# A change to a kernel

A Trainium2 kernel in Tile for eight cores. Each change is traced through the code before it is run; then its result is given, and at the end why.

## The inputs

From the reference program:

~~~python
kernel_name = 'mk_macaron_d1_jaxref_r4_257eb4'
_drawn_inputs = setup_float32
def setup_float32(seed: int=0):
    np.random.seed(seed)
    _w = jnp.asarray
    def _L0_attn_setup():
        import jax, jax.numpy as jnp
        import numpy as np
        MASK_VAL = -1000000000.0
        D_MODEL = 256
        N_HEADS = 16
        key = jax.random.key(0)
        ks = jax.random.split(key, 7)
        b, n, d = (2, 512, D_MODEL)
        def xavier(k, shape):
            fan_in, fan_out = (shape[1], shape[0])
            lim = float(np.sqrt(6.0 / (fan_in + fan_out)))
            return jax.random.uniform(k, shape, jnp.float32, -lim, lim)
        return {'x': jax.random.normal(ks[0], (b, n, d), jnp.float32), 'Wq': xavier(ks[1], (d, d)), 'bq': jnp.zeros((d,), jnp.float32), 'Wkv': xavier(ks[2], (2 * d, d)), 'bkv': jnp.zeros((2 * d,), jnp.float32), 'Wo': xavier(ks[3], (d, d)), 'bo': jnp.zeros((d,), jnp.float32)}
    _L0_attn_in = _L0_attn_setup()
    def _L0_ffn_setup():
        import jax, jax.numpy as jnp
        import numpy as np
        CAPACITY_FACTOR = 1.25
        key = jax.random.key(0)
        ks = jax.random.split(key, 6)
        B, S, H, E = (4, 1024, 256, 8)
        scale = 1.0 / np.sqrt(H)
        return {'tokens': jax.random.normal(ks[0], (B, S, H), dtype=jnp.float32), 'gate_w': jax.random.normal(ks[1], (E, H), dtype=jnp.float32) * scale, 'w1': jax.random.normal(ks[2], (E, H, H), dtype=jnp.float32) * scale, 'b1': jax.random.normal(ks[3], (E, H), dtype=jnp.float32) * 0.01, 'w2': jax.random.normal(ks[4], (E, H, H), dtype=jnp.float32) * scale, 'b2': jax.random.normal(ks[5], (E, H), dtype=jnp.float32) * 0.01}
    _L0_ffn_in = _L0_ffn_setup()
    _d = {'L0_attn_x': _L0_attn_in['x'], 'L0_attn_Wq': _L0_attn_in['Wq'], 'L0_attn_bq': _L0_attn_in['bq'], 'L0_attn_Wkv': _L0_attn_in['Wkv'], 'L0_attn_bkv': _L0_attn_in['bkv'], 'L0_attn_Wo': _L0_attn_in['Wo'], 'L0_attn_bo': _L0_attn_in['bo'], 'L0_ffn_gate_w': _L0_ffn_in['gate_w'], 'L0_ffn_w1': _L0_ffn_in['w1'], 'L0_ffn_b1': _L0_ffn_in['b1'], 'L0_ffn_w2': _L0_ffn_in['w2'], 'L0_ffn_b2': _L0_ffn_in['b2']}
    _x0 = _d['L0_attn_x']
    _d['L0_attn_x'] = jax.random.normal(jax.random.fold_in(jax.random.key(0), 1), (8, 1024, 256), dtype=_x0.dtype)
    del _x0
    return _d
def setup_float32(seed=0):
    import zlib
    import numpy as np
    out = dict(_drawn_inputs(seed))
    spreads = {'L0_attn_bq': (0.0, 0.8), 'L0_attn_bkv': (0.0, 0.1), 'L0_attn_bo': (0.0, 0.1)}
    factors = {}
    for name, (base, spread) in spreads.items():
        noise = np.random.default_rng([zlib.crc32(name.encode()), seed]).standard_normal(out[name].shape)
        drawn = base * np.exp(spread * noise) if base else spread * noise
        out[name] = jnp.asarray(drawn.astype(out[name].dtype))
    for name, factor in factors.items():
        out[name] = (out[name] * factor).astype(out[name].dtype)
    return out
def setup_inputs():
    return {k: jnp.asarray(v).astype(jnp.bfloat16) for k, v in setup_float32(0).items()}
~~~

## The kernel

This version passes the check below.

~~~python
from concourse import mybir, bass
from concourse.masks import make_identity
BF = mybir.dt.bfloat16
F32 = mybir.dt.float32
I32 = mybir.dt.int32
AF = mybir.ActivationFunctionType
ALU = mybir.AluOpType
AX = mybir.AxisListType
RANKS = [list(range(8))]
EPS = 1e-5
CAP = 1280.0
def input_shard_spec():
    return {"L0_attn_x": (("core_a", "core_b", "hbm"), None, None)}
class K:
    pass
CHUNKS = [[0, 1], [2, 3], [4, 5], [6, 7]]
CH = {t: (c, i) for c, ts in enumerate(CHUNKS) for i, t in enumerate(ts)}
def load_all(k):
    nc, c = k.nc, k.const
    ins = k.ins
    k.xs = [c.tile([128, len(ts), 256], BF, name=f"xs{i}") for i, ts in enumerate(CHUNKS)]
    k.wq = c.tile([128, 2, 256], BF, name="wq")
    k.wk = c.tile([128, 2, 256], BF, name="wk")
    k.wv = c.tile([128, 2, 256], BF, name="wv")
    k.wo = c.tile([128, 2, 256], BF, name="wo")
    k.gate = c.tile([8, 256], BF, name="gate")
    k.brow = c.tile([1, 4, 256], BF, name="brow")
    warm = c.tile([1, 2], F32, name="warm")
    nc.vector.memset(warm[:], 0.0)
    k.wkv_in = ins["L0_attn_Wkv"][:, :].rearrange("(o p) i -> p o i", p=128)
    nc.scalar.dma_start(out=k.wq[:], in_=ins["L0_attn_Wq"][:, :].rearrange("(o p) i -> p o i", p=128))
    load_x(k, 0)
    nc.sync.dma_start(out=k.wk[:], in_=k.wkv_in[:, 0:2])
    nc.scalar.dma_start(out=k.brow[:, 0, :], in_=ins["L0_attn_bq"][None, :])
    nc.sync.dma_start(out=k.brow[:, 1:3, :], in_=ins["L0_attn_bkv"][None, :].rearrange("o (a d) -> o a d", a=2))
    nc.scalar.activation(warm[:], warm[:], AF.Exp)
    load_x(k, 1)
    nc.sync.dma_start(out=k.wv[:], in_=k.wkv_in[:, 2:4])
    load_x(k, 2)
    nc.sync.dma_start(out=k.wo[:], in_=ins["L0_attn_Wo"][:, :].rearrange("(o p) i -> p o i", p=128))
    load_x(k, 3)
    nc.sync.dma_start(out=k.gate[:], in_=ins["L0_ffn_gate_w"][:, :])
    nc.sync.dma_start(out=k.brow[:, 3, :], in_=ins["L0_attn_bo"][None, :])
def load_x(k, c):
    a, b = 128 * CHUNKS[c][0], 128 * CHUNKS[c][-1] + 128
    k.nc.sync.dma_start(out=k.xs[c][:], in_=k.ins["L0_attn_x"][0, a:b, :].rearrange("(t p) d -> p t d", p=128))
def constants(k):
    nc, c = k.nc, k.const
    k.zer = c.tile([128, 512], BF, name="zer")
    nc.vector.memset(k.zer[:], 0.0)
    k.ident = c.tile([128, 128], BF, name="ident")
    make_identity(nc, k.ident[:])
    k.hsel = c.tile([128, 8], BF, name="hsel")
    nc.gpsimd.memset(k.hsel[:], 1.0)
    nc.gpsimd.affine_select(out=k.hsel[:], in_=k.hsel[:], compare_op=ALU.is_ge, fill=0.0, base=0, pattern=[[-16, 8]], channel_multiplier=1)
    nc.gpsimd.affine_select(out=k.hsel[:], in_=k.hsel[:], compare_op=ALU.is_ge, fill=0.0, base=15, pattern=[[16, 8]], channel_multiplier=-1)
    k.mhalf = c.tile([128, 2], F32, name="mhalf")
    nc.vector.memset(k.mhalf[:], -0.5)
    k.ones = c.tile([128, 256], BF, name="ones")
    nc.vector.memset(k.ones[:], 1.0)
    k.fail = c.tile([128, 4], BF, name="fail")
    nc.vector.memset(k.fail[:], 0.0)
    k.cm1 = c.tile([128, 8], F32, name="cm1")
    k.cm2 = c.tile([128, 8], F32, name="cm2")
    nc.vector.memset(k.cm1[:], 0.0)
    nc.vector.memset(k.cm2[:], 0.0)
    k.rstd = {}
    k.l1s = c.tile([128, 8, 8], F32, name="l1s")
    for n, w in (("wqT", 256), ("wkT", 256), ("wvT", 256), ("woT", 264), ("wgl", 8)):
        setattr(k, n, c.tile([128, 2, w], BF, name=n))
def masks(k):
    nc, c = k.nc, k.const
    k.mask = c.tile([128, 2, 64], BF, name="mask")
    nc.gpsimd.memset(k.mask[:], 1.0)
    for p0 in (0, 64):
        nc.gpsimd.affine_select(out=k.mask[p0:p0 + 64], in_=k.mask[p0:p0 + 64],
                                compare_op=ALU.is_ge, fill=0.0, base=0, pattern=[[0, 2], [1, 64]], channel_multiplier=-1)
def diag_tiles(k):
    k.pd = [k.pq.tile([128, 4, 256], BF, name=f"pd{i}") for i in range(8)]
    for p in k.pd:
        k.nc.gpsimd.memset(p[:, :, 0:64], 0.0)
def v_consts(k, i):
    nc = k.nc
    ts = CHUNKS[i]
    v = named(k, [128, len(ts), 16, 17], f"v{i}")
    nc.gpsimd.memset(v[:, :, :, 16], 1.0)
    for h in range(2):
        vz = named(k, [128, len(ts), 8, 2, 17], f"vz{i}{h}")
        nc.gpsimd.memset(vz[64:128, :, :, 0, :], 0.0)
        nc.gpsimd.memset(vz[0:64, :, :, 1, :], 0.0)
def norm_weights(k):
    k.hsel2 = k.const.tile([128, 8], BF, name="hsel2")
    k.nc.gpsimd.tensor_scalar(out=k.hsel2[:], in0=k.hsel[:], scalar1=10.25, scalar2=None, op0=ALU.mult)
def block_mask(k):
    nc, c = k.nc, k.const
    k.bm = c.tile([128, 8, 128], BF, name="bm")
    nc.vector.tensor_copy(k.bm[:], k.hsel[:].unsqueeze(2).to_broadcast([128, 8, 128]))
def named(k, shape, name):
    if name not in k.names:
        k.names[name] = k.const.tile(shape, BF, name=name)
    return k.names[name]
def psA(k, shape=None, dtype=F32):
    return psS(k, (128, 2, 512 if dtype == F32 else 1024), dtype)[:, 0, :]
def psB(k, dtype=F32):
    return k.pB.tile([128, 512 if dtype == F32 else 1024], dtype, name="B", tag="B")
def psC(k):
    return k.pC.tile([128, 512], F32, name="C", tag="C")
def psS(k, shape=(128, 2, 512), dtype=F32):
    return k.pS.tile(list(shape), dtype, name="S", tag="S")
def weights_T(k, src, dst, ps):
    nc = k.nc
    for db in range(2):
        for ob in range(2):
            nc.tensor.transpose(ps[:, db * 256 + ob * 128: db * 256 + ob * 128 + 128], src[:, ob, db * 128:db * 128 + 128], k.ident[:])
    nc.scalar.copy(dst[:].rearrange("p d o -> p (d o)"), ps[:, 0:512])
def weights_rest(k):
    nc, c = k.nc, k.const
    gf = c.tile([8, 256], F32, name="gf")
    gm = c.tile([8, 1], F32, name="gm")
    nc.vector.tensor_reduce(out=gm[:], in_=k.gate[:], op=ALU.add, axis=AX.X)
    nc.vector.tensor_scalar(out=gm[:], in0=gm[:], scalar1=1.0 / 256.0, scalar2=None, op0=ALU.mult)
    nc.vector.tensor_scalar(out=gf[:], in0=k.gate[:], scalar1=gm[:, 0:1], scalar2=None, op0=ALU.subtract)
    ghl = c.tile([8, 2, 256], BF, name="ghl")
    nc.vector.tensor_copy(ghl[:, 0, :], gf[:])
    nc.vector.tensor_sub(ghl[:, 1, :], gf[:], ghl[:, 0, :])
    k.ghl = ghl
def weights_gate(k):
    nc, c, ghl = k.nc, k.const, k.ghl
    pg = psB(k, BF)
    for i in range(2):
        for db in range(2):
            nc.tensor.transpose(pg[:, (i * 2 + db) * 8:(i * 2 + db) * 8 + 8], ghl[:, i, db * 128:db * 128 + 128], k.ident[0:8, 0:8])
    k.gT = c.tile([128, 2, 2, 8], BF, name="gT")
    nc.vector.tensor_copy(k.gT[:].rearrange("p a b e -> p (a b e)"), pg[:, 0:32])
def weights_out_T(k):
    ps = psB(k, BF)
    for fb in range(2):
        for ob in range(2):
            k.nc.tensor.transpose(ps[:, fb * 256 + ob * 128: fb * 256 + ob * 128 + 128],
                                  k.wo[:, ob, fb * 128:fb * 128 + 128], k.ident[:])
    return ps
def weights_out2(k):
    nc, c = k.nc, k.const
    pw = psB(k)
    for fb in range(2):
        n = 0
        for ob in range(2):
            for i in range(2):
                nc.tensor.matmul(pw[:, fb * 8:fb * 8 + 8], k.wo[:, ob, fb * 128:fb * 128 + 128], k.gT[:, i, ob, :],
                                 start=(n == 0), stop=(n == 3))
                n += 1
    for i in range(2):
        for b in range(2):
            nc.tensor.matmul(pw[:, 16 + i * 2 + b:17 + i * 2 + b], k.brow[:, 2 + i, b * 128:b * 128 + 128], k.ones[0:1, 0:1],
                             start=True, stop=True)
    wgf = c.tile([128, 2, 8], F32, name="wgf")
    bcol = k.bcol = c.tile([128, 4], BF, name="bcol")
    nc.vector.tensor_copy(wgf[:].rearrange("p a e -> p (a e)"), pw[:, 0:16])
    nc.vector.tensor_copy(bcol[:], pw[:, 16:20])
    nc.vector.tensor_copy(k.woT[:, :, 256:264], wgf[:])
    nc.vector.tensor_sub(k.wgl[:], wgf[:], k.woT[:, :, 256:264])
def weights_out3(k):
    nc, c = k.nc, k.const
    bcol = k.bcol
    pc = psB(k)
    nc.tensor.matmul(pc[0:1, 0:256], k.ones[0:1, 0:1], k.brow[:, 3, :], start=True, stop=False)
    nc.tensor.matmul(pc[0:1, 256:264], bcol[:, 2:3], k.gT[:, 0, 0, :], start=False, stop=False)
    nc.tensor.matmul(pc[0:1, 256:264], bcol[:, 3:4], k.gT[:, 0, 1, :], start=False, stop=False)
    nc.tensor.matmul(pc[0:1, 256:264], bcol[:, 2:3], k.gT[:, 1, 0, :], start=False, stop=False)
    nc.tensor.matmul(pc[0:1, 256:264], bcol[:, 3:4], k.gT[:, 1, 1, :], start=False, stop=False)
    for fb in range(2):
        nc.tensor.matmul(pc[0:1, 256:264], bcol[:, fb:fb + 1], k.wgl[:, fb, :], start=False, stop=False)
        nc.tensor.matmul(pc[0:1, 0:264], bcol[:, fb:fb + 1], k.woT[:, fb, :], start=False, stop=(fb == 1))
    cf = c.tile([1, 264], F32, name="cf")
    k.crow = c.tile([1, 2, 264], BF, name="crow")
    nc.vector.tensor_copy(cf[:], pc[0:1, 0:264])
    nc.gpsimd.tensor_copy(k.crow[:, 0, :], cf[:])
    nc.gpsimd.tensor_tensor(out=k.crow[:, 1, :], in0=cf[:], in1=k.crow[:, 0, :], op=ALU.subtract)
def weights_out4(k):
    nc, c = k.nc, k.const
    pb = psB(k)
    nc.tensor.matmul(pb[:, 0:264], k.ones[0:1, 0:128], k.crow[:, 0, :], start=True, stop=False)
    nc.tensor.matmul(pb[:, 0:264], k.ones[0:1, 0:128], k.crow[:, 1, :], start=False, stop=True)
    k.cb = c.tile([128, 264], F32, name="cb")
    nc.vector.tensor_copy(k.cb[:], pb[:, 0:264])
def ln_stats(k, c):
    nc, w = k.nc, k.work
    n = len(CHUNKS[c])
    xs = k.xs[c]
    mv = k.const.tile([128, n, 2], F32, name=f"mv{c}")
    ve = k.const.tile([128, n], F32, name=f"ve{c}")
    st = w.tile([128, n, 6], F32, name="st")
    for t in range(n):
        nc.vector.bn_stats(out=st[:, t, :], in_=xs[:, t, :])
    for t in range(n):
        nc.vector.bn_aggr(out=mv[:, t, :], in_=st[:, t, :])
    nc.vector.tensor_scalar(out=ve[:], in0=mv[:, :, 1], scalar1=EPS, scalar2=None, op0=ALU.add)
    rstd = k.const.tile([128, n], F32, name=f"rstd{c}")
    k.rstd[c] = rstd
    nc.gpsimd.tensor_tensor(out=rstd[:], in0=ve[:], in1=k.mhalf[:, 0:n], op=ALU.pow)
    k.mv[c], k.ve[c] = mv, ve
def ln_apply(k, c, eng=None):
    n = len(CHUNKS[c])
    xs, mv = k.xs[c], k.mv[c]
    xn = k.const.tile([128, n, 256], BF, name=f"xn{c}")
    for t in range(n):
        (eng or k.nc.vector).tensor_scalar(out=xn[:, t, :], in0=xs[:, t, :], scalar1=mv[:, t, 0:1], scalar2=k.rstd[c][:, t:t + 1],
                                           op0=ALU.subtract, op1=ALU.mult)
    k.xn[c] = xn
def xn_transpose_mm(k, c, px):
    n = len(CHUNKS[c])
    for t in range(n):
        for db in range(2):
            k.nc.tensor.transpose(px[:, db * 128 * n + t * 128:db * 128 * n + t * 128 + 128], k.xn[c][:, t, db * 128:db * 128 + 128], k.ident[:])
def xn_copy(k, c, px, act=False):
    n = len(CHUNKS[c])
    xT = k.const.tile([128, 2, 128 * n], BF, name=f"xT{c}")
    (k.nc.scalar.copy if act else k.nc.vector.tensor_copy)(xT[:], px[:, 0:256 * n].rearrange("p (d n) -> p d n", d=2))
    k.xT[c] = xT
def xn_transpose(k, c, px):
    xn_transpose_mm(k, c, px)
    xn_copy(k, c, px)
def qk_bias(k, c, which, ps):
    m = 128 * len(CHUNKS[c])
    for g in range(2):
        k.nc.tensor.matmul(ps[:, g * m:g * m + m], k.brow[:, which, 128 * g:128 * g + 128], k.ones[0:1, 0:m],
                           start=(g == 0), stop=False, skip_group_check=True)
def qk_mm(k, c, which, ps, bias=False):
    m = 128 * len(CHUNKS[c])
    wT = (k.wqT, k.wkT)[which]
    for g in range(2):
        for db in range(2):
            k.nc.tensor.matmul(ps[:, g * m:g * m + m], wT[:, db, 128 * g:128 * g + 128], k.xT[c][:, db, :], start=(not bias and db == 0),
                               stop=(db == 1), skip_group_check=True)
def bias_cols(k, ps):
    for i in range(4):
        k.nc.tensor.matmul(ps[:, i:i + 1], k.brow[:, i // 2, 128 * (i % 2):128 * (i % 2) + 128], k.ones[0:1, 0:1], start=True, stop=True)
    k.bqk = k.const.tile([128, 4], F32, name="bqk")
    k.nc.vector.tensor_copy(k.bqk[:], ps[:, 0:4])
def qk_evac(k, c, which, ps, act=False):
    m = 128 * len(CHUNKS[c])
    dst = named(k, [128, 2, m], f"{'qk'[which]}T{c}")
    (k.qT, k.kT)[which][c] = dst
    src = ps[:, 0:2 * m].rearrange("p (g n) -> p g n", g=2)
    if act:
        k.nc.scalar.copy(dst[:], src)
    else:
        k.nc.vector.tensor_tensor(out=dst[:], in0=src, in1=k.bqk[:, 2 * which:2 * which + 2].unsqueeze(2).to_broadcast([128, 2, m]), op=ALU.add)
def qk_part(k, c, which, ps):
    qk_mm(k, c, which, ps)
    qk_evac(k, c, which, ps)
def qb_piece(k, t, g, eng):
    c, i = CH[t]
    qb = named(k, [128, 2, 8, 128], f"qB{t}")
    eng.tensor_tensor(out=qb[:, g], in0=k.qT[c][:, g, 128 * i:128 * i + 128].unsqueeze(1).to_broadcast([128, 8, 128]),
                      in1=k.bm[:], op=ALU.mult)
    k.qB[t] = qb
def make_qb(k, t, mask, engs):
    c, i = CH[t]
    qb = named(k, [128, 2, 8, 128], f"qB{t}")
    for g in range(2):
        engs[g].tensor_tensor(out=qb[:, g], in0=k.qT[c][:, g, 128 * i:128 * i + 128].unsqueeze(1).to_broadcast([128, 8, 128]),
                              in1=mask[:], op=ALU.mult)
    k.qB[t] = qb
def v_mm(k, c, t, ps):
    for db in range(2):
        k.nc.tensor.matmul(ps[:, 0:256], k.xT[c][:, db, t * 128:t * 128 + 128], k.wvT[:, db, :], start=(db == 0), stop=(db == 1))
def v_tile(k, c, t):
    ps = psB(k)
    v_mm(k, c, t, ps)
    v_evac(k, c, t, ps)
def v_evac(k, c, t, ps, act=False):
    nc = k.nc
    n = len(CHUNKS[c])
    v = named(k, [128, n, 16, 17], f"v{c}")
    k.v[c] = v
    (nc.scalar.copy if act else nc.vector.tensor_copy)(v[:, t, :, 0:16], ps[:, 0:256].rearrange("p (h j) -> p h j", j=16))
    z0, z1 = [named(k, [128, n, 8, 2, 17], f"vz{c}{h}") for h in range(2)]
    k.vz[c] = (z0, z1)
    nc.gpsimd.tensor_copy(z0[0:64, t, :, 0, :], v[0:64, t, 0:16:2, :])
    nc.gpsimd.tensor_copy(z1[64:128, t, :, 1, :], v[64:128, t, 1:16:2, :])
    nc.sync.dma_start(out=z0[64:128, t, :, 1, :], in_=v[0:64, t, 1:16:2, :])
    nc.sync.dma_start(out=z1[0:64, t, :, 0, :], in_=v[64:128, t, 0:16:2, :])
def gate1(k, c):
    nc, w = k.nc, k.work
    xT = k.xT[c]
    ps = psB(k)
    ts = CHUNKS[c]
    std = w.tile([128, 2], F32, name="std")
    nc.vector.tensor_mul(std[:, 0:len(ts)], k.ve[c][:], k.rstd[c][:])
    for t in range(len(ts)):
        m = 0
        for db in range(2):
            for i in range(2):
                nc.tensor.matmul(ps[:, 8 * t:8 * t + 8], xT[:, db, t * 128:t * 128 + 128], k.gT[:, i, db, :],
                                 start=(m == 0), stop=(m == 3))
                m += 1
    lg = w.tile([128, 2, 8], F32, name="lg")
    nc.vector.tensor_copy(lg[:].rearrange("p t e -> p (t e)"), ps[:, 0:16])
    m8 = w.tile([128, 2, 8], F32, name="m8")
    for t in range(2):
        nc.vector.max(out=m8[:, t, :], in_=lg[:, t, :])
    for t in range(2):
        nc.vector.tensor_scalar(out=k.l1s[:, ts[t], :], in0=lg[:, t, :], scalar1=std[:, t:t + 1], scalar2=None, op0=ALU.mult)
        nc.vector.scalar_tensor_tensor(out=k.cm1[:], in0=lg[:, t, :], scalar=m8[:, t, 1:2], in1=k.cm1[:], op0=ALU.is_ge, op1=ALU.add)
def keep_warm(k, ps, n):
    for _ in range(n):
        k.nc.tensor.matmul(ps, k.zer[:, 0:128], k.zer[:, 0:ps.shape[1]], start=True, stop=True)
def make_sets():
    sets = []
    for t in range(8):
        kinds = [("full", kt) for kt in range(t)]
        kinds.insert((0, 1, 1, 2, 3, 4, 5, 3)[t], ("diag", t))
        if t == 7:
            sets += [(t, kind, g, kt) for g in range(2) for kind, kt in kinds]
        else:
            sets += [(t, kind, g, kt) for kind, kt in kinds for g in range(2)]
    return sets
def scores_mm(k, t, kind, g, kt, S=None):
    nc = k.nc
    if S is None:
        S = psS(k)
    c, i = CH[kt]
    ks = k.kT[c][:, g, 128 * i:128 * i + 128]
    if kind == "full":
        for b in range(2):
            nc.tensor.matmul(S[:, b, :], ks, k.qB[t][:, g, 4 * b:4 * b + 4].rearrange("p h n -> p (h n)"), start=True, stop=True)
        return S
    qv = k.qB[t][:, g].rearrange("p (b a s) n -> p b a s n", a=2, s=2)
    Sv = S[:].rearrange("p b (a n) -> p b a n", a=2)
    for b in range(2):
        for h in range(2):
            for s in range(2):
                a0, a1 = (128, 256) if h == 0 else (64, 128)
                nc.tensor.matmul(Sv[64 * s:64 * s + 64, b, :, a0:a1], ks[:, 64 * h:64 * h + 64], qv[:, b, :, s, 64 * h:128],
                                 start=True, stop=True)
    return S
def scores_exp(k, t, kind, g, kt, S):
    nc = k.nc
    if kind == "full":
        P = k.pp.tile([128, 2, 512], BF, name="P", tag="P")
        o, i = P[:], S[:]
    else:
        P = k.pd[(2 * t + g) % 8]
        o, i = P[:, :, 64:256], S[:].rearrange("p b (a n) -> p (b a) n", a=2)[:, :, 64:256]
    nc.scalar.activation(o, i, AF.Exp, scale=k.scale.get(t, 0.25))
    return P
def diag_mask(k, P):
    pv = P[:, :, 64:192]
    k.nc.vector.tensor_tensor(out=pv, in0=pv, in1=k.mask[:].rearrange("p a n -> p (a n)").unsqueeze(1).to_broadcast([128, 4, 128]),
                              op=ALU.mult)
def get_acc(k, t):
    if t not in k.acc:
        k.acc[t] = psC(k)
    return k.acc[t]
def emit_pv(k, t, kind, g, kt, P):
    nc = k.nc
    fresh = t not in k.acc
    acc = get_acc(k, t)
    c, i = CH[kt]
    v = k.v[c][:, i]
    def mm(out, lhsT, rhs, start=False):
        nc.tensor.matmul(out, lhsT, rhs, start=start, stop=False, skip_group_check=True)
    if kind == "full":
        for j in range(8):
            h = 8 * g + j
            mm(acc[:, 17 * h:17 * h + 17], P[:, j // 4, 128 * (j % 4):128 * (j % 4) + 128], v[:, h, :], start=(fresh and j == 0))
    else:
        z0, z1 = [z[:, i] for z in k.vz[c]]
        for j in range(4):
            q = 4 * g + j
            for h in range(2):
                mm(acc[:, 34 * q:34 * q + 34], P[:, j, 128 - 128 * h:256 - 128 * h],
                   (z0, z1)[h][:, q].rearrange("p s j -> p (s j)"), start=(fresh and h == j == 0))
def finish_norm(k, t, acc=None, gs=(0, 1)):
    nc, w = k.nc, k.work
    if acc is None:
        acc = k.acc.pop(t) if 1 in gs else k.acc[t]
    a, b = 8 * gs[0], 8 * gs[-1] + 8
    av = acc[:, 0:272].rearrange("p (h j) -> p h j", h=16)
    rs = w.tile([128, 16], F32, name="rs")
    nc.vector.reciprocal(rs[:, a:b], av[:, a:b, 16])
    on = named(k, [128, 256], f"on{t}")
    nc.vector.tensor_tensor(out=on[:, 16 * a:16 * b].rearrange("p (h j) -> p h j", j=16), in0=av[:, a:b, 0:16],
                            in1=rs[:, a:b].unsqueeze(2).to_broadcast([128, b - a, 16]), op=ALU.mult)
    k.on[t] = on
def norm_mm(k, c, sq, ps):
    nc = k.nc
    m = 0
    for i in range(2):
        for which in range(2):
            for g in range(2):
                nc.tensor.matmul(ps[:, 8 * m:8 * m + 8], sq[:, which, g, 128 * i:128 * i + 128], (k.hsel, k.hsel2)[which][:],
                                 start=True, stop=True)
                m += 1
    junk = k.work.tile([128, 64], BF, name="junk")
    nc.vector.tensor_scalar(out=junk[:], in0=ps[:, 0:64], scalar1=1024.0, scalar2=None, op0=ALU.is_gt, op1=ALU.max,
                            accum_out=k.fail[:, c:c + 1])
def norm_scale(k, c, ps, one):
    nc = k.nc
    for i in range(c + 1):
        nc.tensor.matmul(ps[:, 64:65], k.ones[:, 0:128], k.fail[:, i:i + 1], start=(i == 0), stop=(i == c))
    s = k.const.tile([128, 1], F32, name=f"scale{c}")
    nc.vector.tensor_scalar(out=s[:], in0=ps[:, 64:65], scalar1=0.0, scalar2=one, op0=ALU.is_le, op1=ALU.mult)
    return s
def scale_q(k, c, ps):
    s = norm_scale(k, c, ps, 1.0)
    k.nc.vector.tensor_scalar(out=k.qT[c][:], in0=k.qT[c][:], scalar1=s[:, 0:1], scalar2=None, op0=ALU.mult)
def squares(k, c):
    sq = k.work.tile([128, 2, 2, 256], BF, name="sq")
    for which, src in enumerate((k.qT[c], k.kT[c])):
        k.nc.vector.tensor_tensor(out=sq[:, which], in0=src[:], in1=src[:], op=ALU.mult)
    return sq
def flag_exchange(k):
    nc, w, cc = k.nc, k.work, k.cc
    cat = w.tile([128, 16], BF, name="cat")
    anyf = w.tile([128, 1], F32, name="anyf")
    nc.vector.tensor_reduce(out=anyf[:], in_=k.fail[:], op=ALU.max, axis=AX.X)
    nc.vector.scalar_tensor_tensor(out=cat[:, 0:8], in0=anyf[:].to_broadcast([128, 8]), scalar=-32768.0, in1=k.cm1[:],
                                   op0=ALU.mult, op1=ALU.add)
    nc.vector.tensor_copy(cat[:, 8:16], k.cm2[:])
    ps = psB(k)
    nc.tensor.matmul(ps[:, 0:16], k.ones[:, 0:128], cat[:], start=True, stop=True)
    mine = w.tile([128, 16], F32, name="mine")
    nc.vector.tensor_copy(mine[:], ps[:, 0:16])
    inc = cc.remote_dma_broadcast_einops(k.call[:], mine[:], remote_sem=cc.sems[8], repeat="R p f -> S p R f")
    cc.wait_inc(cc.sems[8], inc, acquire=[k.call[:]])
def flag_value(k):
    nc, w = k.nc, k.work
    k.tot = k.const.tile([1, 16], F32, name="tot")
    k.le = k.const.tile([1, 2, 8], I32, name="le")
    k.fi = k.const.tile([1, 4], I32, name="fi")
    nc.vector.tensor_reduce(out=k.tot[:], in_=k.call[0:1].rearrange("p r e -> p e r"), op=ALU.add, axis=AX.X)
    nc.vector.tensor_scalar(out=k.le[:].rearrange("p a e -> p (a e)"), in0=k.tot[:], scalar1=CAP, scalar2=None, op0=ALU.is_le)
    nc.vector.tensor_reduce(out=k.fi[:, 0:1], in_=k.le[:].rearrange("p a e -> p (a e)"), op=ALU.max, axis=AX.X)
    nc.vector.tensor_reduce(out=k.fi[:, 1:2], in_=k.le[:, 0, :], op=ALU.max, axis=AX.X)
    return nc.values_load(k.fi[0:1, 0:1])
def slow_path(k):
    nc, tc, ins = k.nc, k.tc, k.ins
    with tc.sbuf_pool(name="sc", bufs=1) as sc, tc.sbuf_pool(name="sw", bufs=1) as sw:
        k.sc, k.sw = sc, sw
        k.identf = sc.tile([128, 128], F32, name="identf")
        nc.gpsimd.tensor_copy(k.identf[:], k.ident[:])
        slow_weights(k)
        x = k.x = sc.tile([128, 8, 256], F32, name="x0")
        k.xTb = sc.tile([128, 2, 1024], BF, name="xTb")
        for t in range(8):
            nc.gpsimd.tensor_copy(x[:, t, :], k.xo[t][:])
        hard = nc.values_load(k.fi[0:1, 1:2], min_val=0, max_val=1)
        with tc.If(hard > 0):
            for t in range(8):
                c, i = CH[t]
                nc.gpsimd.tensor_copy(x[:, t, :], k.xs[c][:, i, :])
        with tc.For_i(0, 2, hint_engines=()) as layer:
            with tc.If(layer + hard > 0):
                slow_moe(k)
            with tc.If(hard > layer):
                slow_attention(k)
        xf = sc.tile([128, 8 * 256], BF, name="xf")
        nc.gpsimd.tensor_copy(xf[:], x[:].rearrange("p t d -> p (t d)"))
        with tc.collective(replica_groups=RANKS, shared_outs=[b[:] for b in k.ball], sems=8) as cc:
            for t in range(8):
                ball = k.ball[t]
                inc = cc.remote_dma_broadcast_einops(ball[:], xf[:, 256 * t:256 * t + 256], remote_sem=cc.sems[t],
                                                     repeat="R p f -> S p R f")
                cc.wait_inc(cc.sems[t], inc, acquire=[ball[:]])
                nc.sync.dma_start(out=k.out[:, t * 128:t * 128 + 128, :].rearrange("r p d -> p r d"), in_=ball[:])
def slow_weights(k):
    nc, sc, sw, ins = k.nc, k.sc, k.sw, k.ins
    b1 = sc.tile([8, 256], BF, name="b1")
    nc.sync.dma_start(out=b1[:], in_=ins["L0_ffn_b1"][:, :])
    pg = psA(k, (128, 1024), BF)
    for db in range(2):
        nc.tensor.transpose(pg[:, 8 * db:8 * db + 8], b1[:, db * 128:db * 128 + 128], k.ident[0:8, 0:8])
    k.b1T = sc.tile([128, 2, 8], F32, name="b1T")
    nc.vector.tensor_copy(k.b1T[:].rearrange("p a e -> p (a e)"), pg[:, 0:16])
    k.gTf = sc.tile([128, 2, 8], F32, name="gTf")
    nc.gpsimd.tensor_tensor(out=k.gTf[:], in0=k.gT[:, 0], in1=k.gT[:, 1], op=ALU.add)
def slow_ln(k, xt):
    nc, sw = k.nc, k.sw
    st = sw.tile([128, 6], F32, name="sst")
    mv = sw.tile([128, 2], F32, name="smv")
    rs = sw.tile([128, 2], F32, name="srs")
    xn = sw.tile([128, 256], F32, name="sxn")
    nc.vector.bn_stats(out=st[:], in_=xt)
    nc.vector.bn_aggr(out=mv[:], in_=st[:])
    nc.vector.tensor_scalar(out=rs[:, 0:1], in0=mv[:, 1:2], scalar1=EPS, scalar2=None, op0=ALU.add)
    nc.gpsimd.tensor_tensor(out=rs[:, 1:2], in0=rs[:, 0:1], in1=k.mhalf[:, 0:1], op=ALU.pow)
    nc.vector.tensor_scalar(out=xn[:], in0=xt, scalar1=mv[:, 0:1], scalar2=rs[:, 1:2], op0=ALU.subtract, op1=ALU.mult)
    ps = psA(k)
    for db in range(2):
        nc.tensor.transpose(ps[:, db * 128:db * 128 + 128], xn[:, db * 128:db * 128 + 128], k.identf[:])
    return ps[:, 0:256].rearrange("p (d n) -> p d n", d=2)
def tile_of(x, t):
    return x[:, bass.ds(t, 1), :].rearrange("p o d -> p (o d)")
def slow_moe(k):
    nc, tc, sc, sw, x = k.nc, k.tc, k.sc, k.sw, k.x
    pr = sc.tile([128, 8, 8], F32, name="pr")
    cm = sc.tile([128, 8], F32, name="scm")
    nc.gpsimd.memset(cm[:], 0.0)
    with tc.For_i(0, 8, iteration_sync="reg_based") as t:
        src = slow_ln(k, tile_of(x, t))
        xf = sw.tile([128, 2, 128], F32, name="xTf")
        nc.vector.tensor_copy(xf[:], src)
        nc.gpsimd.tensor_copy(k.xTb[:, :, bass.ds(t * 128, 128)], xf[:])
        ps = psA(k)
        for db in range(2):
            nc.tensor.matmul(ps[:, 0:8], xf[:, db, :], k.gTf[:, db, :], start=(db == 0), stop=(db == 1))
        lg = sw.tile([128, 8], F32, name="slg")
        m8 = sw.tile([128, 8], F32, name="sm8")
        ex = sw.tile([128, 8], F32, name="sex")
        s = sw.tile([128, 4], F32, name="ssum")
        nc.vector.tensor_copy(lg[:], ps[:, 0:8])
        nc.vector.max(out=m8[:], in_=lg[:])
        nc.vector.tensor_scalar(out=s[:, 0:1], in0=m8[:, 0:1], scalar1=-1.0, scalar2=None, op0=ALU.mult)
        nc.scalar.activation(ex[:], lg[:], AF.Exp, bias=s[:, 0:1])
        nc.vector.tensor_reduce(out=s[:, 1:2], in_=ex[:], op=ALU.add, axis=AX.X)
        nc.vector.reciprocal(s[:, 2:3], s[:, 1:2])
        nc.vector.tensor_scalar(out=s[:, 3:4], in0=s[:, 2:3], scalar1=0.5, scalar2=None, op0=ALU.mult)
        top = sw.tile([128, 8], F32, name="stop")
        nc.vector.tensor_scalar(out=top[:], in0=lg[:], scalar1=m8[:, 1:2], scalar2=None, op0=ALU.is_ge)
        nc.vector.tensor_add(cm[:], cm[:], top[:])
        nc.vector.scalar_tensor_tensor(out=tile_of(pr, t), in0=ex[:], scalar=s[:, 3:4], in1=top[:], op0=ALU.mult, op1=ALU.mult)
    cb = sw.tile([128, 8], BF, name="scb")
    nc.vector.tensor_copy(cb[:], cm[:])
    ps = psA(k)
    nc.tensor.matmul(ps[:, 0:8], k.ones[:, 0:128], cb[:], start=True, stop=True)
    mine = sc.tile([128, 8], F32, name="smine")
    every = sc.tile([128, 8, 8], F32, name="every")
    nc.vector.tensor_copy(mine[:], ps[:, 0:8])
    with tc.collective(replica_groups=RANKS, shared_outs=[every[:]], sems=1) as cc:
        inc = cc.remote_dma_broadcast_einops(every[:], mine[:], remote_sem=cc.sems[0], repeat="R p f -> S p R f")
        cc.wait_inc(cc.sems[0], inc, acquire=[every[:]])
    keep = sc.tile([128, 8], F32, name="skeep")
    nc.vector.tensor_reduce(out=keep[:], in_=every[:].rearrange("p r e -> p e r"), op=ALU.add, axis=AX.X)
    nc.vector.tensor_scalar(out=keep[:], in0=keep[:], scalar1=CAP, scalar2=None, op0=ALU.is_le)
    nc.vector.tensor_tensor(out=pr[:], in0=pr[:], in1=keep[:].unsqueeze(1).to_broadcast([128, 8, 8]), op=ALU.mult)
    kept = sc.tile([1, 8], I32, name="skept")
    nc.vector.tensor_copy(kept[:], keep[0:1, :])
    with tc.For_i(0, 8, hint_engines=()) as e:
        on = nc.values_load(kept[0:1, bass.ds(e, 1)], min_val=0, max_val=1)
        with tc.If(on > 0):
            slow_expert(k, pr, e)
def slow_expert(k, pr, e):
    nc, sw, x = k.nc, k.sw, k.x
    wT = sw.tile([128, 2, 2, 256], BF, name="wT")
    for layer, name in enumerate(("L0_ffn_w1", "L0_ffn_w2")):
        raw = sw.tile([128, 2, 256], BF, name=f"raw{layer}")
        nc.sync.dma_start(out=raw[:], in_=k.ins[name][bass.ds(e, 1)].rearrange("a (o p) i -> p (a o) i", p=128))
        ps = psA(k, (128, 1024), BF)
        for ib in range(2):
            for ob in range(2):
                nc.tensor.transpose(ps[:, ib * 256 + ob * 128:ib * 256 + ob * 128 + 128], raw[:, ob, ib * 128:ib * 128 + 128], k.ident[:])
        nc.vector.tensor_copy(wT[:, layer], ps[:, 0:512].rearrange("p (i o) -> p i o", i=2))
    b2 = sw.tile([128, 256], BF, name="b2")
    nc.sync.dma_start(out=b2[:], in_=k.ins["L0_ffn_b2"][bass.ds(e, 1), :].to_broadcast([128, 256]))
    bb = sw.tile([128, 8, 256], F32, name="bb")
    nc.gpsimd.tensor_tensor(out=bb[:], in0=b2[:].unsqueeze(1).to_broadcast([128, 8, 256]),
                            in1=pr[:, :, bass.ds(e, 1)].to_broadcast([128, 8, 256]), op=ALU.mult)
    nc.gpsimd.tensor_tensor(out=x[:], in0=x[:], in1=bb[:], op=ALU.add)
    for half in range(2):
        hT = sw.tile([128, 2, 512], BF, name="hT")
        for fb in range(2):
            ps = psA(k)
            for db in range(2):
                nc.tensor.matmul(ps[:], wT[:, 0, db, fb * 128:fb * 128 + 128], k.xTb[:, db, half * 512:half * 512 + 512],
                                 start=(db == 0), stop=(db == 1))
            hb = sw.tile([128, 512], F32, name="hb")
            u = sw.tile([128, 512], F32, name="hu")
            nc.vector.tensor_scalar(out=hb[:], in0=ps[:], scalar1=k.b1T[:, fb, bass.ds(e, 1)], scalar2=None, op0=ALU.add)
            nc.vector.tensor_scalar(out=u[:], in0=hb[:], scalar1=-1.0, scalar2=80.0, op0=ALU.mult, op1=ALU.min)
            nc.scalar.activation(u[:], u[:], AF.Exp)
            nc.vector.tensor_scalar(out=u[:], in0=u[:], scalar1=1.0, scalar2=None, op0=ALU.add)
            nc.vector.reciprocal(u[:], u[:])
            nc.vector.tensor_tensor(out=hT[:, fb, :], in0=hb[:], in1=u[:], op=ALU.mult)
        for i in range(4):
            t = 4 * half + i
            ps = psA(k)
            for fb in range(2):
                nc.tensor.matmul(ps[:, 0:256], hT[:, fb, i * 128:i * 128 + 128], wT[:, 1, fb, :], start=(fb == 0), stop=(fb == 1))
            nc.vector.scalar_tensor_tensor(out=x[:, t, :], in0=ps[:, 0:256], scalar=pr[:, t, bass.ds(e, 1)], in1=x[:, t, :],
                                           op0=ALU.mult, op1=ALU.add)
def slow_attention(k):
    nc, tc, sc, sw, x = k.nc, k.tc, k.sc, k.sw, k.x
    big = sc.tile([128, 1920], BF, name="big")
    nc.gpsimd.memset(big[:], 0.0)
    nc.gpsimd.affine_select(out=big[:], in_=big[:], compare_op=ALU.is_ge, fill=-4e9, base=896, pattern=[[-1, 1920]],
                            channel_multiplier=1)
    hs = sc.tile([128, 2, 16], F32, name="hs")
    nc.gpsimd.memset(hs[:], 0.0)
    for g in range(2):
        nc.gpsimd.tensor_copy(hs[:, g, 8 * g:8 * g + 8], k.hsel[:])
    qk = [sc.tile([128, 2, 1024], BF, name=f"s{n}T") for n in "qk"]
    va = sc.tile([128, 8, 16, 17], BF, name="va")
    nc.gpsimd.memset(va[:, :, :, 16], 1.0)
    with tc.For_i(0, 8, iteration_sync="reg_based") as t:
        src = slow_ln(k, tile_of(x, t))
        xb = sw.tile([128, 2, 128], BF, name="xb")
        nc.vector.tensor_copy(xb[:], src)
        for which, wT in enumerate((k.wqT, k.wkT)):
            ps = psA(k)
            for g in range(2):
                for db in range(2):
                    nc.tensor.matmul(ps[:, g * 128:g * 128 + 128], wT[:, db, 128 * g:128 * g + 128], xb[:, db, :],
                                     start=(db == 0), stop=(db == 1))
            nc.vector.tensor_tensor(out=qk[which][:, :, bass.ds(t * 128, 128)], in0=ps[:, 0:256].rearrange("p (g n) -> p g n", g=2),
                                    in1=k.bqk[:, 2 * which:2 * which + 2].unsqueeze(2).to_broadcast([128, 2, 128]), op=ALU.add)
        ps = psA(k)
        for db in range(2):
            nc.tensor.matmul(ps[:, 0:256], xb[:, db, :], k.wvT[:, db, :], start=(db == 0), stop=(db == 1))
        nc.vector.tensor_copy(va[:, bass.ds(t, 1), :, 0:16].rearrange("p o h j -> p (o h) j"), ps[:, 0:256].rearrange("p (h j) -> p h j", j=16))
    with tc.For_i(0, 8, hint_engines=()) as t:
        on = sw.tile([128, 256], BF, name="son")
        with tc.For_i(0, 16, hint_engines=()) as h:
            slow_head(k, big, hs, qk, va, on, t, h)
        pt = psA(k, (128, 1024), BF)
        for fb in range(2):
            nc.tensor.transpose(pt[:, fb * 128:fb * 128 + 128], on[:, fb * 128:fb * 128 + 128], k.ident[:])
        oT = sw.tile([128, 2, 128], BF, name="soT")
        nc.vector.tensor_copy(oT[:].rearrange("p a n -> p (a n)"), pt[:, 0:256])
        pj = psA(k)
        for fb in range(2):
            nc.tensor.matmul(pj[:, 0:256], oT[:, fb, :], k.woT[:, fb, 0:256], start=(fb == 0), stop=(fb == 1))
        nc.vector.tensor_tensor(out=tile_of(x, t), in0=pj[:, 0:256], in1=tile_of(x, t), op=ALU.add)
        nc.gpsimd.tensor_tensor(out=tile_of(x, t), in0=k.cb[:, 0:256], in1=tile_of(x, t), op=ALU.add)
def slow_head(k, big, hs, qk, va, on, t, h):
    nc, sw = k.nc, k.sw
    qm = sw.tile([128, 2, 128], BF, name="qm")
    vh = sw.tile([128, 8, 17], BF, name="vh")
    nc.gpsimd.tensor_copy(vh[:], va[:, :, bass.ds(h, 1), :].rearrange("p t o j -> p t (o j)"))
    for g in range(2):
        nc.vector.tensor_scalar(out=qm[:, g, :], in0=qk[0][:, g, bass.ds(t * 128, 128)], scalar1=hs[:, g, bass.ds(h, 1)],
                                scalar2=None, op0=ALU.mult)
    S = psS(k)
    for b in range(2):
        for g in range(2):
            nc.tensor.matmul(S[:, b, :], qm[:, g, :], qk[1][:, g, 512 * b:512 * b + 512], start=(g == 0), stop=(g == 1))
    sb = sw.tile([128, 1024], F32, name="sb")
    nc.vector.tensor_tensor(out=sb[:], in0=S[:].rearrange("p b n -> p (b n)"), in1=big[:, bass.ds(896 - t * 128, 1024)], op=ALU.add)
    m = sw.tile([128, 2], F32, name="smax")
    nc.vector.tensor_reduce(out=m[:, 0:1], in_=sb[:], op=ALU.max, axis=AX.X)
    nc.vector.tensor_scalar(out=m[:, 1:2], in0=m[:, 0:1], scalar1=-0.25, scalar2=None, op0=ALU.mult)
    P = sw.tile([128, 1024], BF, name="sP")
    nc.scalar.activation(P[:], sb[:], AF.Exp, bias=m[:, 1:2], scale=0.25)
    pt = psA(k, (128, 1024), BF)
    for kt in range(8):
        nc.tensor.transpose(pt[:, kt * 128:kt * 128 + 128], P[:, kt * 128:kt * 128 + 128], k.ident[:])
    pT = sw.tile([128, 1024], BF, name="sPT")
    nc.vector.tensor_copy(pT[:], pt[:, 0:1024])
    o = psA(k)
    for kt in range(8):
        nc.tensor.matmul(o[:, 0:17], pT[:, kt * 128:kt * 128 + 128], vh[:, kt, :], start=(kt == 0), stop=(kt == 7))
    nc.vector.reciprocal(m[:, 0:1], o[:, 16:17])
    nc.vector.tensor_scalar(out=on[:, bass.ds(h * 16, 16)], in0=o[:, 0:16], scalar1=m[:, 0:1], scalar2=None, op0=ALU.mult)
def residual(k, t):
    c, i = CH[t]
    k.xcb[t] = k.work.tile([128, 256], F32, name="xcb")
    k.nc.gpsimd.tensor_tensor(out=k.xcb[t][:], in0=k.xs[c][:, i, :], in1=k.cb[:, 0:256], op=ALU.add)
    k.nc.gpsimd.tensor_tensor(out=k.l1s[:, t, :], in0=k.l1s[:, t, :], in1=k.cb[:, 256:264], op=ALU.add)
def finish_T(k, t, fbs=(0, 1)):
    nc, w = k.nc, k.work
    of = k.on[t]
    pt = psB(k, BF)
    n = len(fbs)
    for i, fb in enumerate(fbs):
        nc.tensor.transpose(pt[:, i * 128:i * 128 + 128], of[:, fb * 128:fb * 128 + 128], k.ident[:])
    oT = named(k, [128, 2, 128], f"oT{t}")
    nc.vector.tensor_copy(oT[:, fbs[0]:fbs[-1] + 1].rearrange("p a n -> p (a n)"), pt[:, 0:128 * n])
    k.oT[t] = oT
def finish_out(k, t):
    nc, w = k.nc, k.work
    oT = k.oT[t]
    pj = psB(k)
    nc.tensor.matmul(pj[:, 0:264], oT[:, 0, :], k.woT[:, 0, :], start=True, stop=False)
    for fb in range(2):
        nc.tensor.matmul(pj[:, 256:264], oT[:, fb, :], k.wgl[:, fb, :], start=False, stop=False, skip_group_check=True)
    nc.tensor.matmul(pj[:, 0:264], oT[:, 1, :], k.woT[:, 1, :], start=False, stop=True)
    xo = k.const.tile([128, 256], BF, name=f"xo{t}")
    nc.vector.tensor_tensor(out=xo[:], in0=pj[:, 0:256], in1=k.xcb[t][:], op=ALU.add)
    send_out(k, t, xo)
    count_top2(k, t, pj[:, 256:264])
def count_top2(k, t, pl):
    nc, w = k.nc, k.work
    lg = w.tile([128, 8], F32, name="lg2")
    nc.vector.tensor_tensor(out=lg[:], in0=pl, in1=k.l1s[:, t, :], op=ALU.add)
    m8 = w.tile([128, 8], F32, name="m8")
    nc.vector.max(out=m8[:], in_=lg[:])
    nc.vector.scalar_tensor_tensor(out=k.cm2[:], in0=lg[:], scalar=m8[:, 1:2], in1=k.cm2[:], op0=ALU.is_ge, op1=ALU.add)
def last_out_start(k):
    nc, t, m = k.nc, 7, 160
    c, i = CH[t]
    Sa, Sb = k.pj7 = psS(k)[:, 0, :], psS(k)[:, 0, :]
    nc.tensor.matmul(Sa[:, 0:m], k.ident[:], k.xs[c][:, i, 0:m], start=True, stop=False)
    for n in range(2):
        nc.tensor.matmul(Sa[:, 0:m], k.ones[0:1, 0:128], k.crow[:, n, 0:m], start=False, stop=False)
    nc.tensor.matmul(Sb[:, 0:264 - m], k.oT[t][:, 0, :], k.woT[:, 0, m:264], start=True, stop=False)
    nc.tensor.matmul(Sb[:, 256 - m:264 - m], k.oT[t][:, 0, :], k.wgl[:, 0, :], start=False, stop=False, skip_group_check=True)
    nc.tensor.matmul(Sa[:, 0:m], k.oT[t][:, 0, :], k.woT[:, 0, 0:m], start=False, stop=False)
def last_out(k):
    nc, w, t, m = k.nc, k.work, 7, 160
    oT, (Sa, Sb) = k.oT[t], k.pj7
    nc.tensor.matmul(Sb[:, 256 - m:264 - m], oT[:, 1, :], k.wgl[:, 1, :], start=False, stop=False, skip_group_check=True)
    nc.tensor.matmul(Sb[:, 0:264 - m], oT[:, 1, :], k.woT[:, 1, m:264], start=False, stop=True)
    nc.tensor.matmul(Sa[:, 0:m], oT[:, 1, :], k.woT[:, 1, 0:m], start=False, stop=True)
    xo = k.const.tile([128, 256], BF, name=f"xo{t}")
    nc.vector.tensor_tensor(out=xo[:, m:256], in0=Sb[:, 0:256 - m], in1=k.xcb[t][:, m:256], op=ALU.add)
    nc.scalar.copy(xo[:, 0:m], Sa[:, 0:m])
    send_out(k, t, xo, (32, 80, 128))
    count_top2(k, t, Sb[:, 256 - m:264 - m])
    flag_exchange(k)
def send_out(k, t, xo, ends=(128,)):
    nc, cc = k.nc, k.cc
    ball = k.ball[t]
    k.xo[t] = xo
    a = 0
    for i, b in enumerate(ends):
        sem = cc.sems[t if i == 0 else 8 + i]
        inc = cc.remote_dma_broadcast_einops(ball[a:b], xo[a:b], remote_sem=sem, repeat="R p f -> S p R f")
        cc.wait_inc(sem, inc, acquire=[ball[a:b]])
        (nc.sync, nc.scalar)[i % 2].dma_start(out=k.out[:, t * 128 + a:t * 128 + b, :].rearrange("r p d -> p r d"), in_=ball[a:b])
        a = b
def prologue(k, emit):
    nc = k.nc
    V, G, ACT = nc.vector, nc.gpsimd, nc.scalar
    SB = lambda: psS(k, (128, 2, 1024), BF)[:, 0, :]
    constants(k)
    warm = psC(k)
    keep_warm(k, warm[:], 5)
    ln_stats(k, 0)
    weights_T(k, k.wq, k.wqT, psS(k, (128, 2, 1024), BF)[:, 0, :])
    weights_T(k, k.wk, k.wkT, SB())
    norm_weights(k)
    block_mask(k)
    bias_cols(k, psB(k))
    ln_apply(k, 0)
    ln_stats(k, 1)
    keep_warm(k, warm[:], 3)
    xn_transpose(k, 0, SB())
    q0, k0 = psS(k)[:, 0, :], psC(k)
    weights_T(k, k.wv, k.wvT, psB(k, BF))
    qk_bias(k, 0, 0, q0)
    qk_bias(k, 0, 1, k0)
    qk_mm(k, 0, 0, q0, bias=True)
    qk_mm(k, 0, 1, k0, bias=True)
    ln_stats(k, 2)
    masks(k)
    ln_apply(k, 1)
    wo = weights_out_T(k)
    x1 = SB()
    xn_transpose_mm(k, 1, x1)
    qk_evac(k, 0, 0, q0, act=True)
    sq0 = k.work.tile([128, 2, 2, 256], BF, name="sq")
    nc.scalar.activation(sq0[:, 1].rearrange("p g n -> p (g n)"), k0[:], AF.Square)
    nc.vector.tensor_tensor(out=sq0[:, 0], in0=k.qT[0][:], in1=k.qT[0][:], op=ALU.mult)
    qk_evac(k, 0, 1, k0, act=True)
    qb_piece(k, 0, 0, V)
    qb_piece(k, 1, 1, G)
    v_consts(k, 0)
    xn_copy(k, 1, x1, act=True)
    nc.scalar.copy(k.woT[:, :, 0:256], wo[:, 0:512].rearrange("p (f o) -> p f o", f=2))
    nps = psS(k)[:, 0, :]
    norm_mm(k, 0, sq0, nps)
    diag_tiles(k)
    v_consts(k, 1)
    S = scores_mm(k, *k.sets[0])
    qb_piece(k, 0, 1, V)
    s = norm_scale(k, 0, nps, 0.25)
    k.scale[0] = k.scale[1] = s[:, 0:1]
    k.pend[0] = scores_exp(k, *k.sets[0], S)
    q1 = psB(k)
    qk_mm(k, 1, 0, q1)
    emit(1)
    qb_piece(k, 1, 0, V)
    k1 = psC(k)
    qk_mm(k, 1, 1, k1)
    emit(2)
    qk_evac(k, 1, 0, q1)
    qk_evac(k, 1, 1, k1)
    emit(3)
    sq1 = squares(k, 1)
    v0 = psC(k)
    for t in range(2):
        v_mm(k, 0, t, v0[:, 256 * t:256 * t + 256])
    nps = psB(k)
    norm_mm(k, 1, sq1, nps)
    emit(4)
    ln_apply(k, 2)
    scale_q(k, 1, nps)
    qb_piece(k, 2, 0, V)
    xn_transpose(k, 2, psB(k, BF))
    emit(5)
    for t in range(2):
        v_evac(k, 0, t, v0[:, 256 * t:256 * t + 256], act=True)
    qb_piece(k, 2, 1, V)
    qb_piece(k, 3, 0, G)
    qb_piece(k, 3, 1, G)
def attention(k):
    nc = k.nc
    V, G, ACT = nc.vector, nc.gpsimd, nc.scalar
    k.sets = sets = make_sets()
    jobs = {}
    def emit(i):
        k.pend[i] = scores_exp(k, *sets[i], scores_mm(k, *sets[i]))
    def at(i, f, *a, **kw):
        jobs.setdefault(i, []).append(lambda: f(*a, **kw))
    late, masks = {}, {}
    def after(i, f, *a):
        late.setdefault(i, []).append(lambda: f(*a))
    diags = [i for i, s in enumerate(sets) if s[1] == "diag"]
    for n, i in enumerate(diags):
        masks.setdefault(max(i + 4, (6, 7, 9, 10)[n] if n < 4 else 0), []).append(i)
    def project(c, ln, xt, q, kk, n1, n2, qb):
        st = {}
        if xt:
            at(ln, ln_apply, k, c)
            at(xt, lambda: xn_transpose(k, c, psB(k, BF)))
        at(q, lambda: qk_part(k, c, 0, psB(k)))
        def kp():
            qk_part(k, c, 1, psC(k) if c == 2 else psB(k))
        at(kk, kp)
        def sq():
            st["sq"] = squares(k, c)
        at(kk, sq)
        def norm():
            st["ps"] = psB(k)
            norm_mm(k, c, st["sq"], st["ps"])
        (after if c == 2 else at)(n1, norm)
        (after if c == 2 else at)(n2, lambda: scale_q(k, c, st["ps"]))
        a, b = CHUNKS[c]
        after(qb, qb_piece, k, a, 0, V)
        after(qb + 1, qb_piece, k, a, 1, V)
        at(qb, qb_piece, k, b, 0, G)
        at(qb, qb_piece, k, b, 1, G)
    at(12, v_consts, k, 2)
    at(24, v_consts, k, 3)
    at(14, ln_stats, k, 3)
    project(2, 0, 0, 8, 9, 12, 13, 14)
    after(10, v_tile, k, 1, 0)
    after(11, v_tile, k, 1, 1)
    after(16, v_tile, k, 2, 0)
    after(18, v_tile, k, 2, 1)
    project(3, 17, 21, 23, 25, 28, 29, 30)
    at(35, v_tile, k, 3, 0)
    at(37, v_tile, k, 3, 1)
    for i, f in ((22, weights_rest), (26, weights_gate), (33, weights_out2), (36, weights_out3), (39, weights_out4)):
        at(i, f, k)
    for c, i in enumerate((38, 41, 43, 45)):
        at(i, gate1, k, c)
    for t in range(7):
        o = 47 + 3 * t
        at(o, residual, k, t)
        at(o, finish_T, k, t)
        at(o + 1, finish_out, k, t)
    at(62, residual, k, 7)
    prologue(k, emit)
    todo = list(range(len(sets)))
    last = {t: max(n for n, s in enumerate(sets) if s[0] == t) for t in range(8)}
    wait = False
    for i in range(6, 84):
        for j in masks.get(i, ()):
            diag_mask(k, k.pend[j])
        for f in jobs.get(i, ()):
            f()
        if i < len(sets):
            emit(i)
        for f in late.get(i, ()):
            f()
        n = 0 if wait else 2
        wait = False
        for _ in range(n):
            if todo and i >= max(10 if todo[0] < 6 else 13, todo[0] + (3 if sets[todo[0]][1] == "full" else 5)):
                j = todo.pop(0)
                t, kind, g, kt = sets[j]
                emit_pv(k, t, kind, g, kt, k.pend.pop(j))
                if t == 7 and j == last[7] - 8:
                    finish_norm(k, t, None, (0,))
                    jobs.setdefault(i + 2, []).append(lambda: finish_T(k, 7, (0,)))
                elif t == 7 and j == last[7]:
                    finish_norm(k, t, None, (1,))
                    last_out_start(k)
                    finish_T(k, t, (1,))
                    last_out(k)
                elif j == last[t]:
                    finish_norm(k, t)
                    wait = t < 7
                    break
def kernel(tc, ins, outs):
    nc = tc.nc
    k = K()
    k.nc, k.tc, k.ins, k.out = nc, tc, ins, outs[0]
    k.names, k.xo, k.mv, k.vz, k.pend = {}, {}, {}, {}, {}
    k.qB, k.kT, k.acc, k.xT, k.xn, k.ve, k.v, k.on, k.oT, k.qT, k.scale, k.xcb = [{} for _ in range(12)]
    ET = mybir.EngineType
    with tc.sbuf_pool(name="const", bufs=1) as k.const, tc.sbuf_pool(name="work", bufs=3) as k.work, \
            tc.psum_pool(name="pS", bufs=3) as k.pS, tc.psum_pool(name="pB", bufs=1) as k.pB, \
            tc.psum_pool(name="pC", bufs=1) as k.pC:
        load_all(k)
        k.ball = [k.const.tile([128, 8, 256], BF, name=f"ball{t}") for t in range(8)]
        k.call = k.const.tile([128, 8, 16], F32, name="call")
        with tc.sbuf_pool(name="pp", bufs=14) as k.pp, tc.sbuf_pool(name="pq", bufs=1) as k.pq, \
                tc.collective(replica_groups=RANKS, shared_outs=[b[:] for b in k.ball] + [k.call[:]], sems=11) as k.cc:
            with tc.manual_schedule(engines={ET.PE, ET.Activation, ET.DVE, ET.Pool}):
                attention(k)
            flag = flag_value(k)
        with tc.If(flag < 1, preferred_fallthrough_block=True) as quick:
            pass
        with quick.Else():
            slow_path(k)
~~~

## The check

Each version is built for the chip and then run in the instruction-level simulator with its race detector on. The run must end, and the outputs must be finite and agree with the reference within bounds. A version can fail by a data race, a semaphore race, a deadlock, NaN or inf, wrong values, a read of memory that it has not written, or a refusal by the build. The simulator fills memory that was never written with NaN and refuses most reads of bytes that still belong to an earlier tile. Tile gives a tile its slot at its first write; tiles of one tag take their slots in the order in which the code first writes them, while other ready work may be reordered; a deadlock over slots is found when the kernel is built.

## Change 1, to the kernel above

~~~diff
--- before.py
+++ after.py
@@ -847,7 +847,7 @@
     for c, i in enumerate((38, 41, 43, 45)):
         at(i, gate1, k, c)
     for t in range(7):
-        o = 47 + 3 * t
+        o = 53 + 3 * t
         at(o, residual, k, t)
         at(o, finish_T, k, t)
         at(o + 1, finish_out, k, t)
~~~

### Trace

1. The diff has one hunk: `o = 47 + 3 * t` becomes `o = 53 + 3 * t`. It moves `residual`, `finish_T` and `finish_out` for t = 0..6 six iterations later. The places touched include tag `xcb` (work, 3 slots), the single bank of tag `B`, `on{t}`, `oT{t}`, `xo{t}`, `l1s`, `cm2`, and semaphores `cc.sems[0..6]`. No shape, engine or operand changes.

2. Do all moved jobs still run? The values of o are 53, 56, 59, 62, 65, 68, 71, and `finish_out` runs at 54 through 72. The loop is `for i in range(6, 84)` and calls `jobs.get(i, ())` even past the 72 sets. So every one is emitted.

3. Are the producers earlier? `on{t}` comes from `finish_norm`, which runs when `last[t]` is popped.
   - First trips: i = 10 pops 0 and 1 (t = 0), i = 11 is skipped, and i = 13 ends t = 1.
   - Middle: t = 4 ends at 28. Set 30 then needs i ≥ 33, and t = 5 ends with set 41 at 45.
   - t = 6 has diagonals 52 and 53; 52 pops at 57, 53 and 54 at 58, and 55 at 59.
   
   `finish_T` for t = 6 is at 71, after 59; for t = 0 it is at 53, after 10. `cb` is written at 39 and `gate1` ends at 45, both before 53. The tiles `on{t}` and `oT{t}` come from `named`, one const tile per name, so waiting longer cannot overwrite them.

4. Can tile 7 now overtake tile 6, so that `flag_exchange` reads `cm2` too early? Tile 7's sets are 56..71, with diagonals 59 and 67.
   - 56 and 57 pop at 61, 58 at 62, 59 and 60 at 64, 61 and 62 at 65, 63 at 66.
   - `finish_norm(k, t, None, (0,))` therefore runs at 66 and queues `finish_T(k, 7, (0,))` for 68.
   - 64, 65, 66 pop at 67, 68, 69. Set 67 needs 72, where 67 and 68 pop; 69 and 70 pop at 73, 71 at 74.
   
   `last_out` is emitted at 74, and `finish_out(6)` with its `count_top2` at 72. The margin is two iterations, but all eight counts still precede `cat`'s copy of `cm2`.

5. Tag `xcb` has a changed order. Formerly the writes ran 0..5, 7, 6. Now i = 62 holds `residual(3)`, then `residual(7)`, because `at(62, residual, k, 7)` is appended after the loop; then come 4 at 65, 5 at 68, 6 at 71. Tile 7 keeps its slot until `last_out` at 74. Does tile 6 then wait for that slot? With slots A, B, C: 0, 1, 2 take A, B, C; 3 and 7 find 0..2 finished (readers at 55, 58, 61); 4, 5 and 6 need one more at a time.

6. A strictly rotating choice would give 3 = A, 7 = B, 4 = C, 5 = A, 6 = B, and 6 would wait on tile 7's read, behind `finish_out(6)` on VectorE: a cycle. However, slots are allocated from a pool of free ones. At 71, tile 4 was last read at 66 and tile 5 at 69, so a slot other than tile 7's can be had. At most tile 7 plus one or two short-lived tiles are live, within three. The suspicion closes on free-slot allocation at the first write.

7. Bank `B`: each `finish_T` writes `pt`, copied out by `nc.vector.tensor_copy`; each `finish_out` writes `pj`, read by the `xo` add and by `count_top2`. At 68 the list is `residual(5)`, `finish_T(5)`, then the appended `finish_T(7, (0,))`; `finish_out(5)` is at 69. Each `B` tile of `finish_T` and `finish_out` is completely written and consumed inside its own call, so neither call holds one while requesting another. At 71, `diag_mask` for set 67 precedes these copies on VectorE and depends only on its earlier exp. At 74 `last_out_start` takes two `S` tiles; emission stopped at 71 and the exps drain on ScalarE, so those slots return, and the moved jobs take no `S` tile.

8. Semaphores: `send_out` uses `sems[t]` once per t, and tile 7 uses 7, 9, 10, with 8 for the flags. Indices and counts do not move, and each `ball{t}` is its own const tile. The broadcasts are merely later, the same on all cores. The bodies behind `wait_inc` are not printed.

9. No PSUM group or arithmetic changes: `finish_out` still opens `pj` with `start=True`, and the `cm2` additions keep order 0..7. The riskiest access is the first write of `xcb[6]` while `xcb[7]` is held; the freed slots of tiles 4 and 5, last read in `finish_out` through `in1=k.xcb[t][:]`, close it. The forecast is a pass, with a slot deadlock as the residual risk.

Verdict before the run: it passes the check (chance of passing: 79 in 100).

### Result

The version passed the check.

## Why change 1 passed

A near version read memory that it had not written, or went out of bounds:

~~~text
concourse.bass_interp.WorkerFailure: Worker process crashed during simulation: 1 (exit code 1), 2 (exit code 1), 3 (exit code 1), 4 (exit code 1), 5 (exit code 1), 6 (exit code 1), 7 (exit code 1), 8 (exit code 1)
Worker 1 raised RuntimeError: Attempt to read data for sbuf tensor l1s_175 (id: 34) accessed memory that's uninitialized
(The other workers' errors are in this exception's `raised`, and on stderr.)
~~~

From that version to this one:

~~~diff
--- before.py
+++ after.py
@@ -843,7 +843,7 @@
     at(35, v_tile, k, 3, 0)
     at(37, v_tile, k, 3, 1)
-    for i, f in ((22, weights_rest), (26, weights_gate), (41, weights_out2), (47, weights_out3), (51, weights_out4)):
+    for i, f in ((22, weights_rest), (26, weights_gate), (33, weights_out2), (36, weights_out3), (39, weights_out4)):
         at(i, f, k)
-    for c, i in enumerate((54, 56, 59, 62)):
+    for c, i in enumerate((38, 41, 43, 45)):
         at(i, gate1, k, c)
     for t in range(7):
~~~

The place most easily broken is `k.l1s`. `residual(k, t)` reads and rewrites `k.l1s[:, t, :]`, and only `gate1` writes that slice first. Const tile `l1s` has no memset, and emission order is the only thing that puts writer before reader: a read emitted first has no write to depend on.

Here `enumerate((38, 41, 43, 45))` puts all four `gate1` calls before the first `residual` at 53, and `weights_out4` at 39 supplies `k.cb`. Moving `o` to `53 + 3 * t` only widens that distance.

The near version used `(54, 56, 59, 62)`. Its diff leaves the `o` line alone, so `residual(k, 0)` at 53 came before `gate1(k, 0)` at 54. The message names `l1s_175` as uninitialized; the only read of that tile emitted before slot 54 is the Pool add `in0=k.l1s[:, t, :]` for t = 0. Its `weights_out4` at 51 still preceded 53, which fits `l1s` rather than `cb` being named. The deciding rule, that unwritten memory may as a rule not be read, comes from the message and the stated check. Nothing was run on a chip.

The later end is safe too: `finish_out` for t = 6 comes at 72, before `last_out` at 74, whose `flag_exchange` reads `cm2`.

The trace in hindsight. The forecast was right. Step 3 decided it: "`gate1` ends at 45, both before 53", though it did not name `l1s`, which steps 6 and 9 passed over for `xcb`.

False: step 3, "t = 4 ends at 28": 27 and 28 take both pops at 32, so set 29 ends it at 33. Step 5, "readers at 55, 58, 61": `finish_out` for 0, 1, 2 runs at 54, 57, 60. Neither changes the verdict.

Step 6 rested on free-slot allocation; the pass rules out the rotation deadlock it described. Step 8 noted unprinted `wait_inc` bodies; that call declares a count for `acquire`, and the run raised no semaphore fault.

To carry over. When numbered emission slots of producers or consumers move in a manual schedule, list for each tile slice the first writer's slot and the first reader's slot. Check const tiles without a memset, such as `l1s`, first.
